# A change to a kernel

A Trainium2 kernel in raw Bass. Each change is traced through the code before it is run; then its result is given, and at the end why.

## The inputs

The reference program's inputs, by name, type and shape:

~~~text
L0_attn_u: float32 [4, 2048, 512]
L0_attn_W_omega: float32 [64, 512]
L0_attn_b_omega: float32 [64]
L0_attn_W_zeta: float32 [64, 512]
L0_attn_b_zeta: float32 [64]
L0_attn_W_B: float32 [128, 512]
L0_attn_b_B: float32 [128]
L0_attn_C: float32 [512, 128]
L0_attn_D_mat: float32 [512, 512]
L0_ffn_W_r: float32 [512, 512]
L0_ffn_W_k: float32 [512, 512]
L0_ffn_W_v: float32 [512, 512]
L0_ffn_mu_r: float32 [512]
L0_ffn_mu_k: float32 [512]
L0_c: float32 [4, 512]
L0_wmod: float32 [512, 3072]
~~~

## The kernel

This version passes the check below. Parts that the changes do not touch are left out, as marked.

~~~python
from contextlib import ExitStack
import numpy as np
import concourse.bass as bass
from concourse import mybir
F32 = mybir.dt.float32
F32R = mybir.dt.float32r
ALU = mybir.AluOpType
ACT = mybir.ActivationFunctionType
B, T, D, M = 4, 2048, 512, 64
P = 128
KC = D // P
CHUNK, UNIT, HALF = 512, 256, 256
CPB = T // CHUNK
UPB = T // UNIT
NCHUNK, NUNIT = B * CPB, B * UPB
TPU, TPC = UNIT // P, CHUNK // P
TOP = 4
DT, OMEGA_MIN, OMEGA_MAX, EPS, GATE_MIN = 0.01, 1e-4, 100.0, 1e-5, 0.25
EXP_CAP = 1e30
A_K, A_R, B_K, B_R, FIRST_K, FIRST_R, SHIFT, NTAB = 0, 4, 8, 12, 16, 20, 24, 28
STEP_ZETA, STEP_OMEGA, STEP_RECIPROCAL = 1, 3, 5
STEP_PREFIX = STEP_RECIPROCAL + 11 + 4 * (TOP - 1) + 5 * ((HALF >> TOP).bit_length() - 1)
STEP_ROOTS = STEP_PREFIX + 6
STEPS = STEP_ROOTS + 2 * (TOP - 1) + 5
EDGES = 2 + 3 * (UPB - 1)
def build(nc, d):
    ctx = ExitStack()
    with ctx:
        def sb(name, shape, dt=F32):
            return ctx.enter_context(nc.sbuf_tensor(name, shape, dt))
        def sem(name):
            return ctx.enter_context(nc.semaphore(name))
        proj = [sb(f"proj_{n}", [P, KC, 256], F32R) for n in ("hi", "lo")]
        wd = [sb(f"wd_{n}", [P, KC, D], F32R) for n in ("hi", "lo")]
        wc = [sb(f"wc_{n}", [P, D], F32R) for n in ("hi", "lo")]
        wk = [sb(f"wk_{n}", [P, KC, D], F32R) for n in ("hi", "lo")]
        wr = [sb(f"wr_{n}", [P, KC, D], F32R) for n in ("hi", "lo")]
        wv = [sb(f"wv_{n}", [P, KC, D], F32R) for n in ("hi", "lo")]
        ident = sb("ident", [P, P])
        scan_bias = sb("scan_bias", [P, 4])
        y_bias = sb("y_bias", [P, 1])
        mu = sb("mu", [P, 2, KC])
        one_minus_mu = sb("one_minus_mu", [P, 2, KC])
        silu_c = sb("silu_c", [P, KC, B])
        c_in = sb("c_in", [P, KC, B])
        tab_h = sb("tab_h", [P, B, 2 * KC])
        tab_m = sb("tab_m", [P, B, NTAB])
        cb1 = sb("cb1", [P, B, KC])
        cur_h = sb("cur_h", [P, 2 * KC])
        cur_m = sb("cur_m", [P, NTAB])
        gate_a = sb("gate_a", [P, D])
        gate_b = sb("gate_b", [P, D])
        minus_half = sb("minus_half", [P, TPC])
        x_in = sb("x_in", [P, TPC, D])
        gate_cols = sb("gate_cols", [P, 3, 2, B * D // P])
        sum1 = sb("sum1", [P, TPC])
        norm_bias1 = sb("norm_bias1", [P, TPC])
        neg_mean1 = sb("neg_mean1", [P, TPC])
        sq1 = sb("sq1", [P, TPC])
        var1 = sb("var1", [P, TPC])
        square_out1 = sb("square_out1", [P, 2, D], mybir.dt.bfloat16)
        square_out2 = sb("square_out2", [P, 2, D], mybir.dt.bfloat16)
        rstd1 = sb("rstd1", [P, TPC])
        h_full = sb("h_full", [P, KC, CHUNK])
        h = [[sb(f"h_{n}{i}", [P, KC, CHUNK], F32R) for n in ("hi", "lo")] for i in range(2)]
        x2 = sb("x2", [P, 4, TPU, D])
        sum2 = sb("sum2", [P, TPU])
        neg_mean2 = sb("neg_mean2", [P, TPU])
        sq2 = sb("sq2", [P, TPU])
        var2 = sb("var2", [P, TPU])
        rstd2 = sb("rstd2", [P, TPU])
        xn2 = sb("xn2", [P, TPU, D])
        last_n = sb("last_n", [P, KC])
        mix_full = sb("mix_full", [P, 2, KC, UNIT])
        mix = [mix_full[:, n] for n in range(2)]
        mixs = [[sb(f"mix_{n}_{w}", [P, KC, UNIT], F32R) for w in ("hi", "lo")] for n in "kr"]
        kk = sb("kk", [P, 2, 2 * UNIT])
        kks = [sb(f"kk_{m}", [P, KC, UNIT], F32R) for m in ("hi", "lo")]
        rt = sb("rt", [P, TPU, D])
        om_pos = sb("om_pos", [P, HALF])
        om_exp = sb("om_exp", [P, HALF])
        ze = sb("ze", [P, HALF])
        hh = sb("hh", [P, HALF])
        ee = sb("ee", [P, HALF])
        f0 = sb("f0", [P, 2, 2, HALF])
        tree = [None] + [sb(f"tree{l}", [P, 2, 3, HALF >> l]) for l in range(1, TOP + 1)]
        prefix = sb("prefix", [P, 2, 2, 3, HALF >> TOP])
        tmp0 = sb("tmp0", [P, 384])
        tmp1 = sb("tmp1", [P, 384])
        state = sb("state", [P, 3, HALF + 1])
        xs = sb("xs", [P, CHUNK])
        xss = [sb(f"xs_{m}", [P, CHUNK], F32R) for m in ("hi", "lo")]
        stage = [x2[:, 0:2].rearrange("p a t n -> p (a t) n"), x2[:, 2:4].rearrange("p a t n -> p (a t) n"),
                 mix_full[:, :].rearrange("p a k t -> p (a k t)").rearrange("p (k n) -> p k n", k=KC),
                 xs[:, :].unsqueeze(1)]
        def banks(name):
            return ctx.enter_context(nc.psum_tensor(name, [P, 2, 512], F32))
        ps_kr, ps_tv, ps_pt, ps_cd = banks("ps_kr"), banks("ps_tv"), banks("ps_pt"), banks("ps_cd")
        s_c = sem("s_c")
        s_const = sem("s_const")
        s_stage = [sem(f"s_stage{i}") for i in range(len(stage))]
        s_cut_hi, s_cut = sem("s_cut_hi"), sem("s_cut")
        s_mod = sem("s_mod")
        s_row = sem("s_row")
        s_cols = sem("s_cols")
        s_tab_h, s_tab_m = sem("s_tab_h"), sem("s_tab_m")
        s_gate_in = sem("s_gate_in")
        s_gate = sem("s_gate")
        s_prep = sem("s_prep")
        s_silu = sem("s_silu")
        s_rows = sem("s_rows")
        s_gate_a, s_gate_b = sem("s_gate_a"), sem("s_gate_b")
        s_pool_const = sem("s_pool_const")
        s_cur_h, s_cur_m = sem("s_cur_h"), sem("s_cur_m")
        s_xin = sem("s_xin")
        s_sum1 = sem("s_sum1")
        s_mean1 = sem("s_mean1")
        s_sq1 = sem("s_sq1")
        s_var1 = sem("s_var1")
        s_rstd1 = sem("s_rstd1")
        s_norm_bias1 = sem("s_norm_bias1")
        s_xn1 = sem("s_xn1")
        s_t1 = sem("s_t1")
        s_h = sem("s_h")
        s_h_hi, s_h_lo = sem("s_h_hi"), sem("s_h_lo")
        s_p = sem("s_p")
        s_pev = sem("s_pev")
        s_wexp = sem("s_wexp")
        s_softln = sem("s_softln")
        s_hh = sem("s_hh")
        s_y_bias = sem("s_y_bias")
        s_rec = sem("s_rec")
        s_xs = sem("s_xs")
        s_xs_hi, s_xs_lo = sem("s_xs_hi"), sem("s_xs_lo")
        s_x2in = [sem(f"s_x2in{r}") for r in range(4)]
        s_cd = sem("s_cd")
        s_gated = sem("s_gated")
        s_x2 = sem("s_x2")
        s_mean2, s_sq2, s_var2 = sem("s_mean2"), sem("s_sq2"), sem("s_var2")
        s_rstd2 = sem("s_rstd2")
        s_xn2 = sem("s_xn2")
        s_t2 = sem("s_t2")
        s_prev = sem("s_prev")
        s_edge = sem("s_edge")
        s_mix = sem("s_mix")
        s_mix_hi = [sem("s_mix_k_hi"), sem("s_mix_r_hi")]
        s_mix_lo = [sem("s_mix_k_lo"), sem("s_mix_r_lo")]
        s_k, s_r, s_v = sem("s_k"), sem("s_r"), sem("s_v")
        s_relu, s_kk = sem("s_relu"), sem("s_kk")
        s_kk_hi, s_kk_lo = sem("s_kk_hi"), sem("s_kk_lo")
        s_rt = sem("s_rt")
        s_rv = sem("s_rv")
        s_rvg = sem("s_rvg")
        s_out = sem("s_out")
        s_stored = sem("s_stored")
        x_rows = d["x"].rearrange("(q i p) n -> q p i n", p=P, i=TPC)
        x_units = d["x"].rearrange("(u i p) n -> u p i n", p=P, i=TPU)
        out_units = d["out"].rearrange("(u i p) n -> u p i n", p=P, i=TPU)
        rows = d["gate_rows"]
        rows_spread = rows.rearrange("g b (q n) -> g (b q) n", n=B * D // P)
        def mod_piece(v):
            return d["wmod"][:, v * D:(v + 1) * D].rearrange("(k p) n -> p k n", p=P)
        def weight_piece(name):
            return d[name].rearrange("(k p) n -> p k n", p=P)
        PIECES = {"sa": 0, "ca": 1, "proj": 2, "wc": 3, "wd": 0, "ga": 1, "sb": 2, "gb": 1, "wr": 0, "cb": 2,
                  "wv": 1, "wk": 2}
        MOD_PART = {"sa": 0, "ca": 1, "ga": 2, "sb": 3, "cb": 4, "gb": 5}
        MODS = [p for p in PIECES if p in MOD_PART]
        WEIGHTS = {"proj": proj, "wd": wd, "wc": wc, "wk": wk, "wr": wr, "wv": wv}
        CUTS = [p for p in PIECES if p in WEIGHTS]
        LANDED, FORMER, landed, owner = {}, {}, {}, {}
        for what, place in PIECES.items():
            landed[place] = landed.get(place, 0) + 16 * (3 if what == "proj" else 1)
            LANDED[what] = landed[place]
            FORMER[what] = owner.get(place)
            owner[place] = what
        def weight_views(what):
            hi, lo = WEIGHTS[what]
            src = stage[PIECES[what]]
            if what == "wc":
                return hi[:, :], lo[:, :], src[:, 0, :]
            return hi[:, :, :], lo[:, :, :], src[:, :, 0:hi.shape[2]]
        block = ctx.enter_context(nc.Block())
        @block.sync
        def _(sp):
            sp.dma_start(c_in[:, :, :], d["c"]).then_inc(s_c, 16)
            sp.dma_start(x_in[:, :, :], x_rows[0]).then_inc(s_xin, 16)
            for what, place in PIECES.items():
                former = FORMER[what]
# ... lines 190 to 199 left out
                elif what == "wc":
                    sp.dma_start(st[:, 0, :], d["wc"]).then_inc(s, 16)
                else:
                    sp.dma_start(st, weight_piece(what)).then_inc(s, 16)
                if what == "ca":
# ... lines 205 to 213 left out
                if what in ("ga", "wk"):
                    q = 1 if what == "ga" else 2
                    sp.wait_ge(s_t1, q * KC)
                    sp.dma_start(x_in[:, :, :], x_rows[q]).then_inc(s_xin, 16)
            sp.wait_ge(s_gate, 1)
            for g in range(2):
# ... lines 220 to 223 left out
            for u in range(3):
                sp.wait_ge(s_cut, CUTS.index("wr" if u < 2 else "wv") + 1)
                sp.dma_start(x2[:, u], x_units[u]).then_inc(s_x2in[u], 16)
            sp.wait_ge(s_t1, 3 * KC)
            sp.dma_start(x_in[:, :, :], x_rows[3]).then_inc(s_xin, 16)
            sp.sem_inc(s_stored, 16)
            for u in range(NUNIT):
# ... lines 231 to 237 left out
                if s % 2 == 1 and u // 2 + 4 < NCHUNK:
                    q = u // 2 + 4
                    sp.wait_ge(s_t1, q * KC)
                    sp.dma_start(x_in[:, :, :], x_rows[q]).then_inc(s_xin, 16)
                sp.wait_ge(s_out, u * TPU + 2 * TPU)
                sp.dma_start(out_units[u], x2[:, u % 4]).then_inc(s_stored, 16)
# ... lines 244 to 247 left out
        def _(pe):
            def product(out, act, weight, acc0=True, acc1=True):
                n = len(act[0])
                mm = None
                for a, w in ((0, 0), (0, 1), (1, 0)):
                    for k in range(n):
                        mm = pe.matmul(out, act[a][k], weight[w][k],
                                       start=acc0 and a == 0 and w == 0 and k == 0,
                                       stop=acc1 and a == 1 and k == n - 1)
                return mm
            def t1_blocks(q, ks):
                for k in ks:
                    for i in range(TPC):
                        mm = pe.transpose(ps_pt[:, k % 2, i * P:(i + 1) * P],
                                          x_in[:, i, k * P:(k + 1) * P], ident[:, :])
                    mm.then_inc(s_t1, 1)
            def projections(q):
                h_q = h[q % 2]
                pe.wait_ge(s_h, q * KC + KC)
                pe.wait_ge(s_h_hi, q * KC + KC)
                pe.wait_ge(s_h_lo, q * KC + KC)
                for m in range(2):
                    product(ps_pt[:, m, :],
                            [[proj[w][:, k, m * P:(m + 1) * P] for k in range(KC)] for w in range(2)],
                            [[h_q[w][:, k, :] for k in range(KC)] for w in range(2)]).then_inc(s_p, 1)
            def h_part(u, banks, tiles=range(TPU)):
                h_q, at = h[(u // 2) % 2], (u % 2) * UNIT
                for i in tiles:
                    t = slice(at + i * P, at + (i + 1) * P)
                    product(banks[:, i, :], [[h_q[w][:, k, t] for k in range(KC)] for w in range(2)],
                            [[wd[w][:, k, :] for k in range(KC)] for w in range(2)], acc1=False)
            def states_part(u, banks, tiles=range(TPU)):
                for i in tiles:
                    t = slice((u % 2) * UNIT + i * P, (u % 2) * UNIT + (i + 1) * P)
                    product(banks[:, i, :], [[xss[w][:, t]] for w in range(2)],
                            [[wc[w][:, :]] for w in range(2)], acc0=False).then_inc(s_cd, 1)
            def t2_blocks(u):
                pe.wait_ge(s_xn2, u * TPU + TPU)
                for k in range(KC):
                    for i in range(TPU):
                        at = (k % 2) * UNIT + i * P
                        mm = pe.transpose(ps_tv[:, k // 2, at:at + P], xn2[:, i, k * P:(k + 1) * P],
                                          ident[:, :])
                    mm.then_inc(s_t2, 1)
            def modulation(what):
                n = MODS.index(what)
                pe.wait_ge(s_stage[PIECES[what]], LANDED[what])
                if n >= 2:
                    pe.wait_ge(s_row, n - 1)
                w = stage[PIECES[what]]
                for k in range(KC):
                    mm = pe.matmul(ps_cd[0:B, n % 2, :], silu_c[:, k, :], w[:, k, :],
                                   start=(k == 0), stop=(k == KC - 1))
                mm.then_inc(s_mod, 1)
            def row_to_columns(what, n):
                pe.wait_ge(s_row, MODS.index(what) + 1)
                if n >= 2:
                    pe.wait_ge(s_tab_h, 1)
                for k in range(KC):
                    mm = pe.transpose(ps_tv[:, n % 2, k * B:(k + 1) * B], rt[0:B, n % 2, k * P:(k + 1) * P],
                                      ident[0:B, 0:B])
                mm.then_inc(s_cols, 1)
            def rest_transposed_in(q):
                for k in (2, 3):
                    pe.wait_ge(s_h, q * KC + k - 1)
                    t1_blocks(q, (k,))
# ... lines 314 to 316 left out
            pe.wait_ge(s_const, 48)
            pe.wait_ge(s_xn1, TPC)
            t1_blocks(0, (0, 1))
            row_to_columns("sa", 0)
# ... lines 321 to 330 left out
            pe.wait_ge(s_pev, 1)
            pe.wait_ge(s_xn1, 2 * TPC)
            t1_blocks(1, (0, 1))
            rest_transposed_in(1)
# ... lines 335 to 345 left out
            pe.wait_ge(s_pev, 2)
            pe.wait_ge(s_xn1, 3 * TPC)
            t1_blocks(2, (0, 1))
            rest_transposed_in(2)
            def k_product(u):
                pe.wait_ge(s_mix_hi[0], u * 2 + 2)
                pe.wait_ge(s_mix_lo[0], u * 2 + 2)
                pe.wait_ge(s_rt, u * TPU + TPU)
                for m in range(KC):
                    mm = product(ps_kr[:, m // 2, (m % 2) * UNIT:(m % 2 + 1) * UNIT],
                                 [[wk[w][:, k, m * P:(m + 1) * P] for k in range(KC)] for w in range(2)],
                                 [[mixs[0][w][:, k, :] for k in range(KC)] for w in range(2)])
                    if m % 2:
                        mm.then_inc(s_k, 1)
            def r_product(u):
                pe.wait_ge(s_mix_hi[1], u * 2 + 2)
                pe.wait_ge(s_mix_lo[1], u * 2 + 2)
                pe.wait_ge(s_relu, u * 2 + 2)
                for i in range(TPU):
                    product(ps_kr[:, i, :],
                            [[mixs[1][w][:, k, i * P:(i + 1) * P] for k in range(KC)] for w in range(2)],
                            [[wr[w][:, k, :] for k in range(KC)] for w in range(2)]).then_inc(s_r, 1)
            def v_product(u):
                pe.wait_ge(s_kk_hi, u * 2 + 2)
                pe.wait_ge(s_kk_lo, u * 2 + 2)
                if u + 1 < NUNIT:
                    pe.wait_ge(s_mix, u * 2 * KC + 4 * KC)
                else:
                    pe.wait_ge(s_rv, u * TPU + TPU)
                for i in range(TPU):
                    product(ps_tv[:, i, :],
                            [[kks[w][:, k, i * P:(i + 1) * P] for k in range(KC)] for w in range(2)],
                            [[wv[w][:, k, :] for k in range(KC)] for w in range(2)]).then_inc(s_v, 1)
            pe.wait_ge(s_cut, len(CUTS))
            pe.wait_ge(s_gated, 2 * TPU)
            for u in range(NUNIT):
# ... lines 382 to 386 left out
                if u % 2 == 0:
# ... lines 388 to 390 left out
                    if u + 2 < NUNIT:
# ... lines 392 to 395 left out
                        states_part(u + 2, ps_cd)
                else:
                    if u + 2 < NUNIT:
                        pe.wait_ge(s_gated, u * TPU + 2 * TPU)
                        h_part(u + 2, ps_cd)
                        states_part(u + 2, ps_cd)
                    if q + 3 < NCHUNK:
                        pe.wait_ge(s_xn1, q * TPC + 4 * TPC)
                        pe.wait_ge(s_pev, q + 3)
                        t1_blocks(q + 3, (0, 1))
# ... lines 406 to 410 left out
        def _(act):
            def sums1(q):
                act.wait_ge(s_xin, q * 16 + 16)
                for i in range(TPC):
                    act.activation(x_in[:, i, :], x_in[:, i, :], ACT.Identity, accum_out=sum1[:, i:i + 1])\
                       .then_inc(s_sum1, 1)
                act.wait_ge(s_sum1, q * TPC + TPC)
                act.activation(neg_mean1[:, :], sum1[:, :], ACT.Identity, scale=-1.0 / D).then_inc(s_mean1, 1)
            def squares(x, neg_mean, scratch, out, count, s_sq):
                for i in range(out.shape[1]):
                    if count + i >= 2:
                        act.wait_ge(s_sq, count + i - 1)
                    act.activation(scratch[:, i % 2, :], x[:, i, :], ACT.Square, bias=neg_mean[:, i:i + 1],
                                   accum_out=out[:, i:i + 1]).then_inc(s_sq, 1)
            def squares1(q):
                act.wait_ge(s_mean1, q + 1)
                squares(x_in, neg_mean1, square_out1, sq1, q * TPC, s_sq1)
            def statistics2(u):
                act.wait_ge(s_x2, u * TPU + TPU)
                act.activation(neg_mean2[:, :], sum2[:, :], ACT.Identity, scale=-1.0 / D).then_inc(s_mean2, 1)
                act.wait_ge(s_mean2, u + 1)
                squares(x2[:, u % 4], neg_mean2, square_out2, sq2, u * TPU, s_sq2)
            def normalise1(q):
                act.wait_ge(s_norm_bias1, q + 1)
                for i in range(TPC):
                    act.activation(x_in[:, i, :], x_in[:, i, :], ACT.Identity, bias=norm_bias1[:, i:i + 1],
                                   scale=rstd1[:, i:i + 1]).then_inc(s_xn1, 1)
            def h_blocks(q, ks):
                if q % CPB == 0:
                    act.wait_ge(s_cur_h, q // CPB + 1)
                if q:
                    act.wait_ge(s_h_lo, q * KC)
                for k in ks:
                    act.wait_ge(s_t1, q * KC + k + 1)
                    act.activation(h_full[:, k, :], ps_pt[:, k % 2, :], ACT.Identity,
                                   bias=cur_h[:, KC + k:KC + k + 1], scale=cur_h[:, k:k + 1]).then_inc(s_h, 1)
            def h_high(q, ks):
                if q >= 2:
                    act.wait_ge(s_cd, q * TPC - TPC)
                for k in ks:
                    act.wait_ge(s_h, q * KC + k + 1)
                    act.activation(h[q % 2][0][:, k, :], h_full[:, k, :], ACT.Identity).then_inc(s_h_hi, 1)
# ... lines 453 to 469 left out
            def softplus_parts(q):
                act.wait_ge(s_pev, q + 1)
                act.activation(om_exp[:, :], om_exp[:, :], ACT.Exp, scale=-1.0).then_inc(s_wexp, 1)
                act.wait_ge(s_wexp, q + 1)
                act.activation(om_exp[:, :], om_exp[:, :], ACT.Ln, bias=1.0).then_inc(s_softln, 1)
            def squared_angle(q):
                act.wait_ge(s_rec, q * STEPS + STEP_OMEGA)
                act.activation(hh[:, :], om_pos[:, :], ACT.Square, scale=DT).then_inc(s_hh, 1)
            def states_out(q):
# ... lines 479 to 486 left out
                if q:
                    act.wait_ge(s_cd, q * TPC)
                act.wait_ge(s_xs, q + 1)
                act.activation(xss[0][:, :], xs[:, :], ACT.Identity).then_inc(s_xs_hi, 1)
# ... lines 491 to 505 left out
            def mix_high(u, n):
                if u:
                    act.wait_ge((s_k, s_r)[n], u * 2)
                for j in range(2):
                    act.wait_ge(s_mix, u * 2 * KC + KC * j + 2 * n + 2)
                    act.activation(mixs[n][0][:, 2 * j:2 * j + 2, :], mix[n][:, 2 * j:2 * j + 2, :], ACT.Identity)\
                       .then_inc(s_mix_hi[n], 1)
            def relu(u):
                if u:
                    act.wait_ge(s_kk_lo, u * 2)
                for i in range(2):
                    act.wait_ge(s_k, u * 2 + i + 1)
                    act.activation(kk[:, i, :], ps_kr[:, i, :], ACT.Relu).then_inc(s_relu, 1)
            def relu_squared(u):
                for i in range(2):
                    act.wait_ge(s_relu, u * 2 + i + 1)
                    act.activation(kk[:, i, :], kk[:, i, :], ACT.Square).then_inc(s_kk, 1)
                if u:
                    act.wait_ge(s_v, u * TPU)
                for i in range(2):
                    act.wait_ge(s_kk, u * 2 + i + 1)
                    act.activation(kks[0][:, 2 * i:2 * i + 2, :], kk[:, i, :].rearrange("p (c t) -> p c t", c=2),
                                   ACT.Identity).then_inc(s_kk_hi, 1)
            def tanh(u):
                act.wait_ge(s_out, u * TPU + TPU)
                for i in range(TPU):
                    act.wait_ge(s_r, u * TPU + i + 1)
                    act.activation(rt[:, i, :], ps_kr[:, i, :], ACT.Tanh, scale=0.5).then_inc(s_rt, 1)
            def weight_high(what):
                act.wait_ge(s_stage[PIECES[what]], LANDED[what])
                hi, _, src = weight_views(what)
                act.activation(hi, src, ACT.Identity).then_inc(s_cut_hi, 1)
            def row_out(what, row):
                act.wait_ge(s_mod, MODS.index(what) + 1)
                act.activation(row, ps_cd[0:B, MODS.index(what) % 2, :], ACT.Identity).then_inc(s_row, 1)
            act.sem_inc(s_rt, TPU)
            act.wait_ge(s_c, 16)
            act.activation(silu_c[:, :, :], c_in[:, :, :], ACT.Exp, scale=-1.0).then_inc(s_silu, 1)
            sums1(0)
            squares1(0)
            act.wait_ge(s_const, 48)
            act.activation(y_bias[:, :], scan_bias[:, 3:4], ACT.Identity, scale=1.0 / DT).then_inc(s_y_bias, 1)
# ... lines 548 to 553 left out
            weight_high("wc")
            weight_high("wd")
            act.wait_ge(s_y_bias, 1)
            projections_out(0)
            softplus_parts(0)
            squared_angle(0)
            row_out("ga", xn2[0:B, 0, :])
            sums1(1)
            squares1(1)
            act.wait_ge(s_cols, 2)
            row_out("sb", rt[0:B, 0, :])
            row_out("gb", xn2[0:B, 1, :])
            normalise1(1)
            weight_high("wr")
            row_out("cb", rt[0:B, 1, :])
            h_blocks(1, range(KC))
            h_high(1, range(KC))
            weight_high("wv")
            weight_high("wk")
            sums1(2)
            states_out(0)
            squares1(2)
            projections_out(1)
            softplus_parts(1)
            squared_angle(1)
            statistics2(0)
            normalise1(2)
            act.wait_ge(s_cut, len(CUTS))
            shifted(0)
            mix_high(0, 0)
            h_blocks(2, (0, 1))
            mix_high(0, 1)
            act.wait_ge(s_xn2, TPU)
            statistics2(1)
            h_high(2, (0, 1))
            h_blocks(2, (2, 3))
            h_high(2, (2, 3))
            for u in range(NUNIT):
                q = u // 2
                next_mix, next_cd, next_t1 = u + 1 < NUNIT, u + 2 < NUNIT, q + 3 < NCHUNK
                relu(u)
                if next_mix:
                    shifted(u + 1)
                if u % 2 == 0:
                    relu_squared(u)
                    if next_mix:
                        mix_high(u + 1, 0)
                    if q + 2 < NCHUNK:
                        projections_out(q + 2)
                    if next_cd:
                        states_out(q + 1)
                    tanh(u)
                    if next_mix:
                        mix_high(u + 1, 1)
                    if q + 2 < NCHUNK:
                        softplus_parts(q + 2)
                    if next_t1:
                        sums1(q + 3)
                    if q + 2 < NCHUNK:
                        squared_angle(q + 2)
                    if next_cd:
                        statistics2(u + 2)
                    if next_t1:
                        squares1(q + 3)
                        normalise1(q + 3)
                else:
                    relu_squared(u)
                    if next_mix:
                        mix_high(u + 1, 0)
                    if next_t1:
                        h_blocks(q + 3, (0, 1))
                        h_high(q + 3, (0, 1))
                    if next_cd:
                        statistics2(u + 2)
                    if next_mix:
                        mix_high(u + 1, 1)
                    if next_t1:
                        h_blocks(q + 3, (2, 3))
                        h_high(q + 3, (2, 3))
                    tanh(u)
        @block.vector
        def _(dve):
            def low(out, full, high, s_low):
                dve.tensor_tensor(out, full, high.bitcast(F32), ALU.subtract).then_inc(s_low, 1)
            def h_low(q, ks):
                for k in ks:
                    dve.wait_ge(s_h_hi, q * KC + k + 1)
                    low(h[q % 2][1][:, k, :], h_full[:, k, :], h[q % 2][0][:, k, :], s_h_lo)
                    yield
            def states_low(q):
                dve.wait_ge(s_xs_hi, q + 1)
                low(xss[1][:, :], xs[:, :], xss[0][:, :], s_xs_lo)
                yield
            def mix_low(u, n):
                for j in range(2):
                    k = slice(2 * j, 2 * j + 2)
                    dve.wait_ge(s_mix_hi[n], u * 2 + j + 1)
                    low(mixs[n][1][:, k, :], mix[n][:, k, :], mixs[n][0][:, k, :], s_mix_lo[n])
                    yield
            def k_low(u):
                for i in range(2):
                    dve.wait_ge(s_kk_hi, u * 2 + i + 1)
                    k = slice(2 * i, 2 * i + 2)
                    low(kks[1][:, k, :], kk[:, i, :].rearrange("p (c t) -> p c t", c=2), kks[0][:, k, :], s_kk_lo)
                    yield
            def new_columns(b, table, cur, s_cur):
                dve.tensor_copy(cur[:, :], table[:, b, :]).then_inc(s_cur, 1)
            def mixes(u):
                b, s = u // UPB, u % UPB
                at = b * EDGES + (0 if s == 0 else 2 + 3 * (s - 1))
                n_edges = 2 if s == 0 else 3
                if s == 0:
                    dve.wait_ge(s_cur_m, b + 1)
                if u:
                    for n in range(2):
                        dve.wait_ge(s_mix_hi[n], u * 2)
                        dve.wait_ge(s_mix_lo[n], u * 2)
                cols = mix_full[:, :, :, 0]
                def both(at):
                    return cur_m[:, at:at + 2 * KC].rearrange("p (n k) -> p n k", n=2)
                if s == 0:
                    dve.tensor_copy(cols, both(FIRST_K)).then_inc(s_edge, 1)
                else:
                    dve.wait_ge(s_edge, at)
                    dve.tensor_tensor(cols, last_n[:, :].unsqueeze(1).broadcast_to([P, 2, KC]), both(B_K), ALU.mult)\
                       .then_inc(s_edge, 1)
                    yield
                    dve.wait_ge(s_edge, at + 1)
                    dve.tensor_tensor(cols, cols, cur_m[:, SHIFT:SHIFT + KC].unsqueeze(1).broadcast_to([P, 2, KC]),
                                      ALU.add).then_inc(s_edge, 1)
                yield
                dve.wait_ge(s_edge, at + n_edges - 1)
                for j in range(2):
                    dve.wait_ge(s_prev, u * 2 + j + 1)
                    if j == 1:
                        dve.tensor_copy(last_n[:, :],
                                        ps_tv[:, :, :].rearrange("p a (c t) -> p (a c) t", c=2)[:, :, UNIT - 1])\
                           .then_inc(s_edge, 1)
                        yield
                    for n, alpha in ((0, A_K), (1, A_R)):
                        for c in range(2):
                            k = 2 * j + c
                            dve.scalar_tensor_tensor(mix[n][:, k, :], ps_tv[:, j, c * UNIT:(c + 1) * UNIT],
                                                     cur_m[:, alpha + k:alpha + k + 1], mix[n][:, k, :],
                                                     ALU.mult, ALU.add).then_inc(s_mix, 1)
                            yield
            def residual(u, banks=ps_cd, gated=xn2):
                b, r = u // UPB, u % 4
                if u % UPB == 0:
                    dve.wait_ge(s_gate_a, b * 16 + 16)
                if gated is xn2 and u:
                    dve.wait_ge(s_t2, u * KC)
                for i in range(TPU):
                    dve.wait_ge(s_cd, u * TPU + i + 1)
                    dve.tensor_tensor(gated[:, i, :], banks[:, i, :], gate_a[:, :], ALU.mult).then_inc(s_gated, 1)
                    yield
                dve.wait_ge(s_x2in[r], u // 4 * 16 + 16)
                for i in range(TPU):
                    dve.wait_ge(s_gated, u * TPU + i + 1)
                    dve.scalar_tensor_tensor(x2[:, r, i, :], gated[:, i, :], 1.0, x2[:, r, i, :], ALU.mult, ALU.add,
                                             accum_out=sum2[:, i:i + 1]).then_inc(s_x2, 1)
                    yield
            def normalise2(u):
                dve.wait_ge(s_rstd2, u + 1)
                for i in range(TPU):
                    dve.tensor_scalar(xn2[:, i, :], x2[:, u % 4, i, :], neg_mean2[:, i:i + 1], rstd2[:, i:i + 1],
                                      ALU.add, ALU.mult).then_inc(s_xn2, 1)
                    yield
            def read_out(u):
                for i in range(TPU):
                    dve.wait_ge(s_v, u * TPU + i + 1)
                    dve.wait_ge(s_rt, u * TPU + TPU + i + 1)
                    dve.scalar_tensor_tensor(rt[:, i, :], rt[:, i, :], 1.0, ps_tv[:, i, :], ALU.add, ALU.mult)\
                       .then_inc(s_rv, 1)
                    yield
            def gated_out(u):
                if u % UPB == 0:
                    dve.wait_ge(s_gate_b, u // UPB * 16 + 16)
                for i in range(TPU):
                    dve.wait_ge(s_rv, u * TPU + TPU + i + 1)
                    dve.tensor_tensor(rt[:, i, :], rt[:, i, :], gate_b[:, :], ALU.mult).then_inc(s_rvg, 1)
                    yield
                for i in range(TPU):
                    dve.wait_ge(s_rvg, u * TPU + i + 1)
                    dve.tensor_tensor(x2[:, u % 4, i, :], x2[:, u % 4, i, :], rt[:, i, :], ALU.add).then_inc(s_out, 1)
                    yield
            def tmp(t, *shape):
                n = int(np.prod(shape))
                if len(shape) == 3:
                    return t[:, 0:n].rearrange("p (a b c) -> p a b c", a=shape[0], b=shape[1])
                return t[:, 0:n].rearrange("p (a b) -> p a b", a=shape[0])
            def recurrence(q):
                base, s, f = q * STEPS, q % CPB, f0[:, q % 2]
                def after(n):
                    dve.wait_ge(s_rec, base + n)
                dve.wait_ge(s_pev, q + 1)
                dve.tensor_scalar(ze[:, :], ze[:, :], EXP_CAP, 1.0, ALU.min, ALU.add).then_inc(s_rec, 1)
                yield
                dve.wait_ge(s_softln, q + 1)
                dve.tensor_tensor(om_pos[:, :], om_pos[:, :], om_exp[:, :], ALU.add).then_inc(s_rec, 1)
                yield
                after(2)
                dve.tensor_scalar(om_pos[:, :], om_pos[:, :], OMEGA_MIN, OMEGA_MAX, ALU.max, ALU.min)\
                   .then_inc(s_rec, 1)
                yield
                dve.wait_ge(s_hh, q + 1)
                after(STEP_ZETA)
                dve.scalar_tensor_tensor(ze[:, :], hh[:, :], 1.0, ze[:, :], ALU.add, ALU.mult).then_inc(s_rec, 1)
                yield
                after(STEP_RECIPROCAL - 1)
                dve.reciprocal(ee[:, :], ze[:, :]).then_inc(s_rec, 1)
                yield
                n, c = STEP_RECIPROCAL, HALF // 2
                e1, e2, h1, h2 = (a[:, i:HALF:2] for a in (ee, hh) for i in range(2))
                f1, f2 = f[:, :, 0:HALF:2], f[:, :, 1:HALF:2]
                m = tree[1]
                neg_e, hf, r = tmp0[:, 0:c], tmp0[:, c:2 * c], tmp(tmp1, 2, c)
                dve.tensor_tensor(m[:, 0, 1, :], h1, h2, ALU.add).then_inc(s_rec, 1)
                yield
                dve.tensor_tensor(hf, h2, f1[:, 1, :], ALU.mult).then_inc(s_rec, 1)
                yield
                dve.tensor_tensor(r[:, 1, :], f1[:, 0, :], f1[:, 1, :], ALU.add).then_inc(s_rec, 1)
                yield
                after(n)
                dve.scalar_tensor_tensor(neg_e, e1, -1.0, e2, ALU.mult, ALU.mult).then_inc(s_rec, 1)
                yield
                after(n + 2)
                dve.tensor_tensor(r[:, 0, :], f1[:, 0, :], hf, ALU.subtract).then_inc(s_rec, 1)
                yield
                after(n + 4)
                dve.scalar_tensor_tensor(m[:, 0, 0, :], h2, -1.0, neg_e, ALU.add, ALU.mult).then_inc(s_rec, 1)
                yield
                dve.scalar_tensor_tensor(m[:, 1, 1, :], h1, -1.0, neg_e, ALU.add, ALU.mult).then_inc(s_rec, 1)
                yield
                dve.tensor_scalar(m[:, 1, 0, :], neg_e, -2.0, None, ALU.mult).then_inc(s_rec, 1)
                yield
                dve.tensor_tensor(m[:, 0, 1, :], m[:, 0, 1, :], neg_e, ALU.mult).then_inc(s_rec, 1)
# ... lines 791 to 794 left out
                after(n + 10)
                dve.tensor_tensor(m[:, :, 2, :], r, f2, ALU.add).then_inc(s_rec, 1)
                yield
                n += 11
                for l in range(1, TOP):
# ... lines 800 to 808 left out
                    after(n + 2)
                    dve.tensor_tensor(tree[l + 1][:, :, :, :], t0, t1, ALU.add).then_inc(s_rec, 1)
                    yield
                    after(n + 3)
                    dve.tensor_tensor(tree[l + 1][:, :, 2, :], tree[l + 1][:, :, 2, :], second[:, :, 2, :],
                                      ALU.add).then_inc(s_rec, 1)
                    yield
                    n += 4
                cur, c, reach, turn = tree[TOP][:, :, :, :], HALF >> TOP, 1, 0
                while reach < c:
# ... lines 819 to 829 left out
                    after(n + 2)
                    dve.tensor_tensor(new[:, :, :, reach:c], t0, t1, ALU.add).then_inc(s_rec, 1)
                    yield
                    after(n + 4)
                    dve.tensor_tensor(new[:, :, 2, reach:c], new[:, :, 2, reach:c], second[:, :, 2, :], ALU.add)\
                       .then_inc(s_rec, 1)
                    yield
# ... lines 837 to 843 left out
                if s == 0:
                    dve.memset(state[lo, 0:2, 0], 0.0).then_inc(s_rec, 1)
                else:
                    dve.tensor_copy(state[lo, 0:2, 0], state[up, 0:2, HALF]).then_inc(s_rec, 1)
                yield
# ... lines 849 to 852 left out
                after(n + 2)
                dve.tensor_reduce(state[lo, 0:2, HALF], t[lo], mybir.AxisListType.X, ALU.add).then_inc(s_rec, 1)
                yield
                after(n + 3)
# ... lines 857 to 864 left out
                dve.tensor_reduce(state[:, 0:2, HALF // c:HALF + 1:HALF // c], t.rearrange("p i j c -> p i c j"),
                                  mybir.AxisListType.X, ALU.add).then_inc(s_rec, 1)
                yield
                n += 6
                assert n == STEP_ROOTS
                for l in range(TOP - 1, 0, -1):
# ... lines 871 to 878 left out
                    after(n + 1)
                    dve.tensor_reduce(to[:, 0:2], t.rearrange("p i j c -> p i c j"), mybir.AxisListType.X, ALU.add)\
                       .then_inc(s_rec, 1)
                    yield
# ... lines 883 to 888 left out
                yield
                dve.tensor_tensor(r[:, 1, :], frm[:, 0, :], frm[:, 1, :], ALU.add).then_inc(s_rec, 1)
                yield
                after(n + 1)
# ... lines 893 to 897 left out
                after(n + 4)
                dve.tensor_tensor(to[:, 0:2], r, f[:, :, 0:HALF:2], ALU.add).then_inc(s_rec, 1)
                yield
                assert n + 5 == STEPS
            def run(*steps):
                for g in steps:
                    for _ in g:
                        pass
            def take(steps, count):
                for _ in range(count):
                    next(steps, None)
            def beside(steps, main, per):
                for _ in main:
                    take(steps, per)
            prep = [0]
            def then(ins):
                prep[0] += 1
                ins.then_inc(s_prep, 1)
            def after_prep():
                dve.wait_ge(s_prep, prep[0])
            def columns(n, out, add):
                dve.wait_ge(s_cols, n + 1)
                src = ps_tv[:, n % 2, 0:KC * B].rearrange("p (k b) -> p b k", k=KC)
                return dve.tensor_scalar(out, src, add, None, ALU.add)
            def gates():
                g, sign, size = gate_cols[:, 0], gate_cols[:, 1], gate_cols[:, 2]
# ... lines 924 to 928 left out
                after_prep()
                then(dve.tensor_scalar(size, size, GATE_MIN, None, ALU.max))
                then(dve.tensor_scalar(sign[:, 0], sign[:, 0], -1.0, 1.0, ALU.add, ALU.mult))
                then(dve.tensor_scalar(sign[:, 1], sign[:, 1], -1.0, 0.5, ALU.add, ALU.mult))
                yield
                after_prep()
                dve.tensor_tensor(g, sign, size, ALU.mult).then_inc(s_gate, 1)
                yield
            def mixer_table():
                shift = tab_m[:, :, SHIFT:SHIFT + KC]
                then(dve.tensor_scalar(one_minus_mu[:, :, :], mu[:, :, :], -1.0, 1.0, ALU.mult, ALU.add))
                then(columns(2, shift, 0.0))
                then(columns(3, cb1[:, :, :], 1.0))
                yield
                after_prep()
                for at, a, col in ((A_R, cb1, mu[:, 0:1, :]), (A_K, cb1, mu[:, 1:2, :]),
                                   (B_R, cb1, one_minus_mu[:, 0:1, :]), (B_K, cb1, one_minus_mu[:, 1:2, :]),
                                   (FIRST_R, None, mu[:, 0:1, :]), (FIRST_K, None, mu[:, 1:2, :])):
                    src = shift if a is None else a[:, :, :]
                    then(dve.tensor_tensor(tab_m[:, :, at:at + KC], src, col.broadcast_to([P, B, KC]), ALU.mult))
                    yield
# ... lines 950 to 954 left out
            dve.sem_inc(s_rv, TPU)
            dve.sem_inc(s_out, TPU)
            dve.wait_ge(s_silu, 1)
            then(dve.tensor_scalar(silu_c[:, :, :], silu_c[:, :, :], EXP_CAP, 1.0, ALU.min, ALU.add))
            after_prep()
            then(dve.reciprocal(silu_c[:, :, :], silu_c[:, :, :]))
            after_prep()
            dve.tensor_tensor(silu_c[:, :, :], silu_c[:, :, :], c_in[:, :, :], ALU.mult).then_inc(s_silu, 1)
            dve.wait_ge(s_const, 48)
            then(columns(0, tab_h[:, :, KC:2 * KC], 0.0))
            columns(1, tab_h[:, :, 0:KC], 1.0).then_inc(s_tab_h, 1)
            after_prep()
            dve.wait_ge(s_tab_h, 1)
            new_columns(0, tab_h, cur_h, s_cur_h)
            run(h_low(0, range(KC)))
            rec, later = recurrence(0), recurrence(1)
            take(rec, 40)
            beside(rec, gates(), 3)
            run(rec)
            run(h_low(1, range(KC)))
            run(states_low(0))
            run(mixer_table(), residual(0))
            take(later, 8)
            run(normalise2(0))
            run(residual(1, ps_kr, rt))
            dve.wait_ge(s_cut, len(CUTS))
            beside(later, mixes(0), 1)
            run(mix_low(0, 0))
            take(later, 6)
            beside(later, normalise2(1), 2)
            run(mix_low(0, 1))
            take(later, 6)
            run(h_low(2, range(KC)))
            rec = later
            for u in range(NUNIT):
                q, b, s = u // 2, u // UPB, u % UPB
                next_mix, next_cd, next_t1 = u + 1 < NUNIT, u + 2 < NUNIT, q + 3 < NCHUNK
                if s + 1 == UPB and next_mix:
                    new_columns(b + 1, tab_m, cur_m, s_cur_m)
                if u % 2 == 0:
                    if u:
                        beside(rec, read_out(u - 1), 2)
                        beside(rec, gated_out(u - 1), 2)
                    if next_mix:
                        beside(rec, mixes(u + 1), 1)
                    beside(rec, k_low(u), 2)
                    run(rec)
                    rec = recurrence(q + 2) if q + 2 < NCHUNK else iter(())
                    if next_mix:
                        run(mix_low(u + 1, 0))
                    if next_cd:
                        run(states_low(q + 1))
                    take(rec, 1)
                    if next_mix:
                        run(mix_low(u + 1, 1))
                    take(rec, 2)
                    if next_cd:
                        run(residual(u + 2))
                        take(rec, 3)
                    beside(rec, read_out(u), 2)
                    if next_cd:
                        beside(rec, normalise2(u + 2), 1)
                else:
                    if s // 2 + 3 == CPB and next_t1:
                        new_columns(b + 1, tab_h, cur_h, s_cur_h)
                    beside(rec, gated_out(u - 1), 2)
                    if next_mix:
                        beside(rec, mixes(u + 1), 1)
                    if next_cd:
                        beside(rec, residual(u + 2), 1)
                    beside(rec, k_low(u), 1)
                    if next_mix:
                        run(mix_low(u + 1, 0))
                    if next_t1:
                        beside(rec, h_low(q + 3, (0, 1)), 1)
                    if next_mix:
                        run(mix_low(u + 1, 1))
                    if next_cd:
                        beside(rec, normalise2(u + 2), 1)
                    if next_t1:
                        beside(rec, h_low(q + 3, (2, 3)), 1)
            run(read_out(NUNIT - 1))
            run(gated_out(NUNIT - 1))
        @block.gpsimd
        def _(pool):
            def rstd_of(sq, var, rstd, index, s_sq, s_var, s_rstd):
                n = sq.shape[1]
                pool.wait_ge(s_sq, index * n + n)
                pool.tensor_scalar(var[:, :], sq[:, :], 1.0 / D, EPS, ALU.mult, ALU.add).then_inc(s_var, 1)
                pool.wait_ge(s_var, index + 1)
                pool.tensor_tensor(rstd[:, :], var[:, :], minus_half[:, 0:n], ALU.pow).then_inc(s_rstd, 1)
            def rstd1_of(q):
                rstd_of(sq1, var1, rstd1, q, s_sq1, s_var1, s_rstd1)
                pool.wait_ge(s_rstd1, q + 1)
                pool.tensor_tensor(norm_bias1[:, :], neg_mean1[:, :], rstd1[:, :], ALU.mult).then_inc(s_norm_bias1, 1)
            def rstd2_of(u):
                rstd_of(sq2, var2, rstd2, u, s_sq2, s_var2, s_rstd2)
            def weight_low(what):
                pool.wait_ge(s_cut_hi, CUTS.index(what) + 1)
                hi, lo, src = weight_views(what)
                pool.tensor_tensor(lo, src, hi.bitcast(F32), ALU.subtract).then_inc(s_cut, 1)
            pool.memset(minus_half[:, :], -0.5).then_inc(s_pool_const, 1)
            pool.wait_ge(s_pool_const, 1)
            rstd1_of(0)
            weight_low("proj")
            weight_low("wc")
            weight_low("wd")
            rstd1_of(1)
            weight_low("wr")
            weight_low("wv")
            weight_low("wk")
            rstd1_of(2)
            rstd2_of(0)
            rstd2_of(1)
            for u in range(NUNIT):
                q = u // 2
                if u + 2 < NUNIT:
                    rstd2_of(u + 2)
                if u % 2 == 0 and q + 3 < NCHUNK:
                    rstd1_of(q + 3)
def kernel(**inputs):
    import concourse.bacc as bacc
    from concourse.bass_utils import run_bass_kernel_spmd
    def a(name):
        return np.asarray(inputs["L0_" + name])
    def t(w):
        return np.ascontiguousarray(w.T)
    b_b = a("attn_b_B")
    arrays = {
        "x": a("attn_u").reshape(B * T, D),
        "c": np.ascontiguousarray(a("c").T.reshape(KC, P, B).transpose(1, 0, 2)),
        "ident": np.eye(P, dtype=np.float32),
        "scan_bias": np.ascontiguousarray(np.stack(
            [np.tile(v, 2) for v in (a("attn_b_omega"), a("attn_b_zeta"), b_b[:M], b_b[M:])], axis=1)),
        "mu": np.ascontiguousarray(np.stack(
            [a("ffn_mu_r").reshape(KC, P).T, a("ffn_mu_k").reshape(KC, P).T], axis=1)),
        "wmod": a("wmod"),
        "w_omega": t(a("attn_W_omega")), "w_zeta": t(a("attn_W_zeta")), "w_b": t(a("attn_W_B")),
        "wd": t(a("attn_D_mat")), "wc": t(a("attn_C")),
        "wk": t(a("ffn_W_k")), "wr": t(a("ffn_W_r")), "wv": t(a("ffn_W_v")),
    }
    arrays = {k: np.ascontiguousarray(v) for k, v in arrays.items()}
    nc = bacc.Bacc("TRN2", target_bir_lowering=False, num_devices=1, dynamic_dma_scratch_size=1024)
    dram = {k: nc.dram_tensor(f"in_{k}", v.shape, F32, kind="ExternalInput").ap() for k, v in arrays.items()}
    dram["gate_rows"] = nc.dram_tensor("gate_rows", [2, B, D], F32, kind="Internal").ap()
    dram["out"] = nc.dram_tensor("out", [B * T, D], F32, kind="ExternalOutput").ap()
    build(nc, dram)
    r = run_bass_kernel_spmd(nc, [{f"in_{k}": v for k, v in arrays.items()}], core_ids=[0])
    return np.asarray(r.results[0]["out"]).reshape(B, T, D)
~~~

## The check

Each version is built for the chip and then run in the instruction-level simulator with its race detector on. The run must end, and the outputs must be finite and agree with the reference within bounds. A version can fail by a data race, a semaphore race, a deadlock, NaN or inf, wrong values, a read of memory that it has not written, or a refusal by the build. The simulator fills memory that was never written with NaN and refuses most reads of bytes that still belong to an earlier tile.

## Change 1, to the kernel above

~~~diff
--- before.py
+++ after.py
@@ -57,6 +57,8 @@
         norm_bias1 = sb("norm_bias1", [P, TPC])
         neg_mean1 = sb("neg_mean1", [P, TPC])
         sq1 = sb("sq1", [P, TPC])
+        bn_parts = sb("bn_parts", [P, TPC, 6])
+        bn = sb("bn", [P, TPC, 2])
         var1 = sb("var1", [P, TPC])
         square_out1 = sb("square_out1", [P, 2, D], mybir.dt.bfloat16)
         square_out2 = sb("square_out2", [P, 2, D], mybir.dt.bfloat16)
@@ -119,6 +121,7 @@
         s_var1 = sem("s_var1")
         s_rstd1 = sem("s_rstd1")
         s_norm_bias1 = sem("s_norm_bias1")
+        s_bn = sem("s_bn")
         s_xn1 = sem("s_xn1")
         s_t1 = sem("s_t1")
         s_h = sem("s_h")
@@ -607,14 +610,11 @@
                         mix_high(u + 1, 1)
                     if q + 2 < NCHUNK:
                         softplus_parts(q + 2)
-                    if next_t1:
-                        sums1(q + 3)
                     if q + 2 < NCHUNK:
                         squared_angle(q + 2)
                     if next_cd:
                         statistics2(u + 2)
                     if next_t1:
-                        squares1(q + 3)
                         normalise1(q + 3)
                 else:
                     relu_squared(u)
@@ -726,6 +726,19 @@
                     dve.scalar_tensor_tensor(rt[:, i, :], rt[:, i, :], 1.0, ps_tv[:, i, :], ALU.add, ALU.mult)\
                        .then_inc(s_rv, 1)
                     yield
+            def statistics1(q):
+                dve.wait_ge(s_xin, q * 16)
+                dve.wait_ge(s_norm_bias1, q)
+                for i in range(TPC):
+                    dve.bn_stats(bn_parts[:, i, :], x_in[:, i, :]).then_inc(s_bn, 1)
+                    yield
+                for i in range(TPC):
+                    dve.wait_ge(s_bn, (q - 3) * TPC + i + 1)
+                    dve.bn_aggr(bn[:, i, :], bn_parts[:, i, :]).then_inc(s_sq1, 1)
+                    yield
+                dve.wait_ge(s_sq1, q * TPC + TPC)
+                dve.tensor_scalar(neg_mean1[:, :], bn[:, :, 0], -1.0, None, ALU.mult).then_inc(s_mean1, 1)
+                yield
             def gated_out(u):
                 if u % UPB == 0:
                     dve.wait_ge(s_gate_b, u // UPB * 16 + 16)
@@ -1008,6 +1021,8 @@
                     if next_mix:
                         run(mix_low(u + 1, 1))
                     take(rec, 2)
+                    if next_t1:
+                        run(statistics1(q + 3))
                     if next_cd:
                         run(residual(u + 2))
                         take(rec, 3)
@@ -1044,8 +1059,15 @@
                 pool.wait_ge(s_var, index + 1)
                 pool.tensor_tensor(rstd[:, :], var[:, :], minus_half[:, 0:n], ALU.pow).then_inc(s_rstd, 1)
             def rstd1_of(q):
-                rstd_of(sq1, var1, rstd1, q, s_sq1, s_var1, s_rstd1)
+                if q < 3:
+                    rstd_of(sq1, var1, rstd1, q, s_sq1, s_var1, s_rstd1)
+                else:
+                    pool.wait_ge(s_sq1, q * TPC + TPC)
+                    pool.tensor_scalar(var1[:, :], bn[:, :, 1], 1.0, EPS, ALU.mult, ALU.add).then_inc(s_var1, 1)
+                    pool.wait_ge(s_var1, q + 1)
+                    pool.tensor_tensor(rstd1[:, :], var1[:, :], minus_half[:, :], ALU.pow).then_inc(s_rstd1, 1)
                 pool.wait_ge(s_rstd1, q + 1)
+                pool.wait_ge(s_mean1, q + 1)
                 pool.tensor_tensor(norm_bias1[:, :], neg_mean1[:, :], rstd1[:, :], ALU.mult).then_inc(s_norm_bias1, 1)
             def rstd2_of(u):
                 rstd_of(sq2, var2, rstd2, u, s_sq2, s_var2, s_rstd2)
~~~

### Trace

1. The diff, hunk by hunk.
   - SBUF: new `bn_parts` [P, 4, 6] (96 bytes per partition) and `bn` [P, 4, 2] (32 bytes).
   - Semaphore: new `s_bn`.
   - ACT main loop: `sums1(q + 3)` and `squares1(q + 3)` are removed; `normalise1(q + 3)` stays.
   - DVE: new generator `statistics1(q)`, which waits on `s_xin`, `s_norm_bias1`, `s_bn` and `s_sq1`. It reads `x_in`, writes `bn_parts`, `bn` and `neg_mean1`, and increments `s_bn`, `s_sq1` and `s_mean1`.
   - DVE loop: `run(statistics1(q + 3))` is added on even u, after `take(rec, 2)`.
   - Pool: `rstd1_of` takes its variance from `bn[:, :, 1]` for q >= 3, and gains a wait on `s_mean1`.

2. Space. The large buffers total 224140 bytes per partition: weights 77824, `h` and `h_full` 40960, `x2` 16384, the mixer buffers 40960, scan buffers and the rest. The small tables add 1548, which gives 225688. With 128 more the total is 225816. The limit is 224 KiB, 229376 bytes, less the 1024 requested as DMA scratch: 228352. About 2.5 KB remains, which also covers small padding. One more semaphore leaves the count under the 256 on the core that the Trainium skill's overview gives, of which some are reserved.

3. Operands. `bn_stats` reads [P, 512] fp32 from SBUF and writes six values; `bn_aggr` reads these six and writes two. Both are single-input VectorE instructions in SBUF. `neg_mean1` takes `bn[:, :, 0]`, four elements with step 2, and `var1` takes `bn[:, :, 1]` on Pool; no operand is in PSUM. The second aggregate is a variance, so dropping the factor 1/D in `var1` is consistent.

4. Waits removed with the ACT block. `sums1(q)` held `act.wait_ge(s_xin, q * 16 + 16)`, `act.wait_ge(s_sum1, q * TPC + TPC)` and the increment of `s_mean1`. `squares1(q)` held the wait on `s_mean1` and the increments of `s_sq1`. For q >= 3, ACT no longer waits on `s_xin`. The remaining `normalise1(q)` waits only for `s_norm_bias1 >= q + 1`.

5. Does the replacement cover the load? Each x_in load adds 16 to `s_xin`. Load 0 brings it to 16, load 1 (after "ga") to 32, load 2 (after "wk") to 48, and load 3, after `sp.wait_ge(s_t1, 3 * KC)`, to 64. So chunk q is present at q * 16 + 16, as the kept `sums1(0)` to `sums1(2)` require: 16, 32, 48. The new line is `dve.wait_ge(s_xin, q * 16)`. The first call is `statistics1(3)` at u = 0, which waits for 48. That is the full count of load 2, which `sums1(2)` already waited for. Load 3 need not have landed, or even been issued.

6. Could another wait order DVE after load 3? The second wait, `dve.wait_ge(s_norm_bias1, q)`, is 3 at q = 3, met by Pool's `rstd1_of(2)`; it concerns chunk 2. Before it, DVE has run `h_low(2, ...)`, which through `s_h_hi`, `s_h` and `s_t1` implies that all twelve `t1_blocks` of chunks 0 to 2 finished. That is the condition on which SP issues load 3, not its completion. Other DVE waits, such as `s_prev`, `s_mix_hi`, `s_kk_hi` and `s_xs_hi`, lead to mixer and scan work on chunks 0 to 2. The printed consumers of chunk 3, `normalise1(3)` and `t1_blocks(3, ...)`, come after the statistics. The left-out helpers `projections_out`, `states_out` and `shifted` sit between, and nothing printed ties them to load 3. The DMA writes `x_in[:, :, :]` whole and its increment goes to `s_xin`; the Trainium skill's DMA page says that only the full increment means the data has landed. So `dve.bn_stats(bn_parts[:, i, :], x_in[:, i, :])` reads bytes that load 3 writes, with no order between them.

7. The same fault spreads. `normalise1(3)` on ACT writes `x_in` after `s_norm_bias1 >= 4`, a chain that starts in the same early DVE read, so it too is unordered with load 3. At u = 2, `statistics1(4)` waits for 64, load 3's count, while load 4 runs to 80. This comes later than step 6. The last call, `statistics1(15)` at u = 24, waits for 240 where load 15 ends at 256: the same one-load shortfall.

8. `s_bn` and the scratch buffers. At q = 3 the four `bn_stats` raise `s_bn` to 4 and the aggregates wait for 1, 2, 3, 4; at q = 4 they wait for 5 to 8. Rewriting `bn_parts` at q = 4 follows the wait `s_sq1 >= 16` of q = 3, by which the aggregates had finished. `bn` is rewritten after `s_norm_bias1 >= 4`, and Pool's read of `bn[:, :, 1]` comes before that through `s_var1` and `s_rstd1`. These accesses close.

9. Two engines on `s_sq1` and `s_mean1`. ACT brings `s_sq1` to 12 and `s_mean1` to 3. DVE's first `s_sq1` increment follows `s_norm_bias1 >= 3`, which follows Pool's `wait_ge(s_sq1, 12)` and `wait_ge(s_mean1, 3)`. The ACT and DVE increments therefore do not overlap; q = 3 ends at 16 and 4. `neg_mean1` is overwritten after Pool's read of it, by the same wait, and ACT's Square reads ended by `s_sq1 >= 12`.

10. Deadlock. DVE at u = 0 needs Pool's `rstd1_of(2)`, which precedes Pool's loop. Pool then needs `rstd2_of(2)` before `rstd1_of(3)`. That needs `residual(2)`, which DVE runs right after `statistics1(3)`, and ACT's `statistics2(2)`, which stands before `normalise1(3)`. At u = 2, `s_norm_bias1 >= 4` depends on those only. No cycle appears among the printed lines.

11. Weighing. The space, operands, new counts and ordering of the scratch buffers close. The wait for `q * 16` is one load short, and the removal on ACT leaves no other wait for load 3. The first unordered pair is the load of chunk 3 into `x_in` against `bn_stats` at u = 0. It is unordered on every schedule, even where the load happens to land early. If the read is early the statistics would also be wrong, but the race is met first. The forecast is a data race on `x_in`.

Verdict before the run: it fails with a data race (chance of passing: 3 in 100).

### Result

The version failed with a data race.

~~~text
RaceCondition: Single-core race (core 0)
READ(x_in) without proper synchronization with prior op WRITE(x_in) that updates s_xin to 64, but this READ only waited on s_xin >= 48. The prior op is SDMA packets on HWDGE queue of SP (qSPDynamicHW) engines 0,1,2,3,4,5,6,7,8,9,10,11,12,13,14,15 (#32 on engine 0).
Prior Instruction I-102 :  SP DMACopy wait:S[s_t1]>=12 out=[dt.float32@x_in_set:[[2048, 128], [512, 4], [1, 512]]] in=[dt.float32@in_x_set+786432:[[512, 128], [65536, 4], [1, 512]]] queue=qSPDynamicHW mode=Copy oob_is_err=True cce_op=AluOpType.bypass single_packet=False ant_dge_precooked=True  update:S[s_xin]+=16
Current Instruction I-8623 : DVE BNStats wait:S[s_norm_bias1]>=3 out=[dt.float32@bn_parts_set:[[24, 128], [1, 6]]] in=[dt.float32@x_in_set:[[2048, 128], [1, 512]]]  update:S[s_bn]++1
~~~

## Trying a fix

Steps 5 and 6 found this fault: the DMA that takes `s_xin` to 64 is load 3 (I-102), and 48 is `q * 16` in `statistics1(3)`. The repair must supply one load more, at the single place where chunks 3 to 15 are awaited.

~~~diff
--- before.py
+++ after.py
@@ -728,5 +728,5 @@
                     yield
             def statistics1(q):
-                dve.wait_ge(s_xin, q * 16)
+                dve.wait_ge(s_xin, q * 16 + 16)
                 dve.wait_ge(s_norm_bias1, q)
                 for i in range(TPC):
~~~

Chunk q is complete at q * 16 + 16, from 64 for chunk 3 to 256 for chunk 15, before `bn_stats` reads it. Each next load follows the transposes of the chunk before, so counts do not mix, and `rstd1` and `norm_bias1` are rewritten only after `normalise1` has used them. VectorE now blocks for a load inside its loop, but load 4 needs only work of u = 0 and u = 1. The left-out SP lines and the bounds on values remain the small risks. Chance of passing: 91 in 100.

The patched version passed the check.

The run confirms the missing load was the whole fault that the check could see; the patched version was not run on a chip. The patch cures it and keeps the statistics on VectorE. No other printed wait on `s_xin` falls short. The forecast's "needs only work of u = 0 and u = 1" is too narrow: SP also passes waits before its loop, such as `s_gate` and `s_t1` at 12.

## Why change 1 failed

The deciding rule comes from the Trainium skill's DMA page: a load's data has landed only once its full increment has arrived, and here that is the increment of the chunk being read, not of the one before. In the passing kernel `act.wait_ge(s_xin, q * 16 + 16)` in `sums1` protected these reads. A chip running the failing version could read chunk 2's normalised rows or a mixture (not run).

The trace in hindsight. Step 5 decided it, and step 6 rightly closed the other waits. Step 2 is false: "The large buffers total 224140" should be 225164. Its totals "225688" and "225816" become 226712 and 226840, and "About 2.5 KB remains" becomes 1512 bytes under 228352; the kernel still fits, by that count. In the patched version VectorE waits for 64 before chunk 3's consumers let `s_t1` reach 16 and release load 4. The passing run settles, for the simulator, the doubts over operands, `s_bn` and deadlock. Step 6 set aside `projections_out`, `states_out` and `shifted`, left out in whole or in part; the reported race confirms that they gave no order.

To carry over. When a reader of a DMA-filled buffer moves to another engine, recount the new wait from the first load: with 16 per load and chunk q the load numbered from 0, it must reach q * 16 + 16, unless another wait already orders the reader after that load. The count names that load only if the increments of later loads are ordered after this wait or after the increments that it counts.
